# A change to a kernel

A Trainium2 kernel in raw Bass. Each change is traced through the code before it is run; then its result is given, and at the end why.

## The inputs

From the reference program:

~~~python
kernel_name = 'mk_decoder_preln_d2_seqx_r8_989d7f'
~~~

The reference program's inputs, by name, type and shape:

~~~text
x: float32 [64, 64, 128]
ctx_1024: float32 [64, 64, 128]
L0_attn_Wq: float32 [128, 128]
L0_attn_Wk: float32 [128, 128]
L0_attn_Wv: float32 [128, 128]
L0_attn_Wbeta: float32 [128, 4]
L0_attn_Wo: float32 [128, 128]
L0_attn_g_norm: float32 [32]
L0_xattn_Wq: float32 [128, 128]
L0_xattn_Wk: float32 [128, 128]
L0_xattn_Wv: float32 [128, 128]
L0_xattn_Wo: float32 [128, 128]
L0_ffn_Wqkv: float32 [6, 128, 3072]
L0_ffn_q_scale: float32 [6, 64]
L0_ffn_k_scale: float32 [6, 64]
L0_ffn_Wo: float32 [6, 1024, 128]
L0_ffn_ln_g: float32 [6, 128]
L0_ffn_ln_b: float32 [6, 128]
L0_ffn_W1: float32 [6, 128, 682]
L0_ffn_b1: float32 [6, 682]
L0_ffn_W2: float32 [6, 341, 128]
L0_ffn_b2: float32 [6, 128]
L1_attn_Wq: float32 [128, 128]
L1_attn_bq: float32 [128]
L1_attn_Wk: float32 [128, 128]
L1_attn_bk: float32 [128]
L1_attn_Wv: float32 [128, 128]
L1_attn_bv: float32 [128]
L1_attn_Wo: float32 [128, 128]
L1_attn_bo: float32 [128]
L1_xattn_Wi_w: float32 [8, 384]
L1_xattn_Wi_b: float32 [8]
L1_xattn_Wf_w: float32 [8, 384]
L1_xattn_Wf_b: float32 [8]
L1_xattn_gn_w: float32 [128]
L1_xattn_gn_b: float32 [128]
L1_ffn_gate: float32 [128, 16]
L1_ffn_W1: float32 [16, 128, 256]
L1_ffn_b1: float32 [16, 256]
L1_ffn_W2: float32 [16, 256, 128]
L1_ffn_b2: float32 [16, 128]
~~~

## The kernel

This version passes the check below. Parts that the changes do not touch are left out, as marked.

~~~python
from contextlib import ExitStack
import numpy as np
import concourse.bass as bass
from concourse import mybir
F32 = mybir.dt.float32
U32 = mybir.dt.uint32
BF = mybir.dt.bfloat16
ALU = mybir.AluOpType
ACT = mybir.ActivationFunctionType
AX = mybir.AxisListType.X
NT = 32
DEPTH = 6
DI = 341
BLK = [(0, 128), (128, 128), (256, 85)]
NEG = -2.0 ** 100
def shape_constants():
    c = {}
    i = np.arange(128)
    b, s = i // 64, i % 64
    same = b[:, None] == b[None, :]
    c["ident"] = np.eye(128)
    sh = np.zeros((128, 128))
# ... lines 23 to 34 left out
    c["id32"] = np.tile(np.eye(32), (4, 1))
# ... lines 36 to 41 left out
    half = np.arange(0, 64, 2, dtype=np.float32)
# ... lines 43 to 53 left out
    c["rotc"] = np.tile(np.concatenate([cq, ck], 1), (2, 1))
    c["rots"] = np.tile(np.concatenate([sq, sk], 1), (2, 1))
# ... lines 56 to 59 left out
    c["iota"] = np.tile(np.arange(16.0), (128, 1))
    return {k: np.ascontiguousarray(v, dtype=np.float32) for k, v in c.items()}
MARKS = {}
ENG = ("pe", "act", "dve", "pool")
AB_ORDER = {
# ... lines 65 to 70 left out
DE_ORDER = {
# ... lines 72 to 87 left out
EXPERTS = "ABCDEFGHIJKLMNOP"
C_ORDER = {
# ... lines 90 to 97 left out
NORM = ("d1", "d2", "d3", "d", "d4")
# ... lines 99 to 106 left out
SLOT = {"ab": 12.999, "c": 11.246, "de": 24.357}
BEGIN = {
# ... lines 109 to 112 left out
EMPTIED = {
    "1x": ("act x",), "1o": ("dve o",), "2tr": ("act tr",), "2o": ("dve o",),
}
for _h in "01":
    EMPTIED.update({"1q" + _h: ("dve q" + _h,), "1k" + _h: ("dve k" + _h,), "1v" + _h: ("act v" + _h,),
                    "1a" + _h: ("act a" + _h,), "1b" + _h: ("act b" + _h,), "1p" + _h: ("act p" + _h,)})
for _n in "012":
    EMPTIED.update({"2g" + _n: ("act g" + _n,), "2a" + _n: ("dve a" + _n,)})
AB_EMPTIED = {
    "X": ("act X",), "J": ("dve Q",), "T": ("act T",), "G": ("act D", "dve q"), "Z": ("act Z",), "W": ("act W",), "V": ("dve U",),
    "O": ("dve N",), "o": ("act o",), "w": ("dve w",), "x": ("act x",), "v": ("act v",), "q": ("act q",),
    "s": ("dve s0", "dve s1"), "p0": ("act p0",), "p1": ("act p1",), "u": ("dve n",), "t": ("act t",), "y": ("dve y",),
}
for _l in "1234":
    AB_EMPTIED.update({"a" + _l: ("act a" + _l,), "b" + _l: ("dve d" + _l,)})
AB_PAIRS = ("G", "s", "u")
DE_EMPTIED = {
    "X1": ("act X1",), "J": ("dve a", "dve v"), "T": ("act T",), "s": ("dve c0", "dve c1"), "p0": ("act p0",), "p1": ("act p1",),
    "u": ("dve n",), "t": ("act t",), "w": ("dve w",), "xc": ("act xc",), "g": ("dve ge",), "cs": ("dve cs",), "G": ("dve C",),
    "om": ("dve md",), "ct": ("act ct",), "av": ("dve hh",), "X3": ("act X3",), "g3": ("act x3",), "gT": ("act gT",),
    "b2": ("dve b2",),
}
for _x in EXPERTS:
    DE_EMPTIED.update({"h" + _x: ("act h" + _x, "act k" + _x), "o" + _x: ("dve x" + _x,)})
DE_PAIRS = ("s", "G", "u")
class Unit:
    def __init__(self, kind, stage, ring, base, **at):
        self.kind, self.stage, self.ring = kind, stage, ring
        self.base = dict(base)
        self.marks = MARKS[kind + "f" if at.get("last") or at.get("l") == 0 and kind == "C1" else kind]
        self.count = dict.fromkeys(ENG, 0)
        self.at = at
        for e in ENG:
            base[e] += len(self.marks[e])
    def on(self, e, mark):
        return f"{self.stage}_{e}{self.ring}", self.base[e] + self.marks[e].index(mark) + 1
    def name(self, e, mark, sems):
        assert self.marks[e][self.count[e]] == mark, (self.kind, e, mark, self.marks[e][self.count[e]])
        self.count[e] += 1
        return sems[f"{self.stage}_{e}{self.ring}"]
# ... lines 153 to 155 left out
    def __init__(self, eng, sems):
        self.eng, self.sems, self.got = eng, sems, {}
    def wait_ge(self, name, value):
        if self.got.get(name, 0) < value:
            self.eng.wait_ge(self.sems[name], value)
            self.got[name] = value
def ring_units(kinds, stage, rings):
    base = [dict.fromkeys(ENG, 0) for _ in range(rings)]
    out, before = [], [None] * rings
    for n, k in enumerate(kinds):
        if k is None:
            out.append(None)
            continue
        u = Unit(k[0], stage, n % rings, base[n % rings], **k[1])
        u.prev = before[n % rings]
        before[n % rings] = u
        out.append(u)
    return out
def build(nc, din, out, stages=("A", "B", "C", "D", "E", "F"), depth=DEPTH):
    with ExitStack() as ctx:
        def sb(name, shape, dt=F32):
            return ctx.enter_context(nc.sbuf_tensor(name, shape, dt))
        PS = [ctx.enter_context(nc.psum_tensor(f"ps{p}", [128, 1024], F32)) for p in range(4)]
        bank = [PS[i // 2][:, 512 * (i % 2):512 * (i % 2) + 512] for i in range(8)]
        x_sb = sb("x_sb", [128, NT, 128])
        y_sb = sb("y_sb", [128, NT, 128])
        c_sb = y_sb
        OF = 8192
        O1, O2, OQS = OF, OF + 682, OF + 1066
        WB = sb("WB", [128, OF + 1066 + 128])
        SETS = {
            "a": ("ident", "WA", "lev", "id32", "upd64", "WoA", "gA"),
            "b": ("XWq", "XWk", "XWv", "XWo", "causm", "hm8"),
            "c": ("shift", "bandm", "rotc", "rots", "lng", "lnb", "b1"),
            "d": ("upd", "id64", "hm16", "half", "caus01", "iota", "D_W", "D_b", "D_Wo", "D_bo", "E_W", "E_b", "E_gw", "E_gb", "F_gate", "F_b1", "F_b2"),
        }
        T = {n: sb("t_" + n, list(din[n].shape)) for names in SETS.values() for n in names}
        ident = T["ident"]
        halfn = sb("halfn", [128, 8])
        woA = sb("woA", [128, 128])
        rc = sb("rc", [128, 2, 2, 64])
        rs = sb("rs", [128, 2, 2, 64])
        XS = sb("XS", [128, 4, 128])
        BIG = sb("BIG", [128, 25600])
        BUF = [BIG[:, 6400 * p:6400 * p + 6400] for p in range(4)]
        V9 = [sb(f"V9{p}", [128, 16 * 9]) for p in range(4)]
        V17 = [sb(f"V17{p}", [128, 8 * 17]) for p in range(3)]
        xn_ = [sb(f"xn{p}", [128, 128]) for p in range(4)]
        st_ = [sb(f"st{p}", [128, 4, 6]) for p in range(8)]
        mv_ = [sb(f"mv{p}", [128, 4, 2]) for p in range(8)]
        sm_ = [sb(f"sm{p}", [128, 7, 32]) for p in range(8)]
        st0 = sb("stF", [128, 4, 6])
        mv0 = sb("mvF", [128, 4, 2])
        ui = sb("ui", [128, 2, 8], U32)
        def bc_mid(ap, n):
            return ap.unsqueeze(1).broadcast_to([ap.shape[0], n, ap.shape[1]])
        def bc(ap, n):
            return ap.unsqueeze(2).broadcast_to([ap.shape[0], ap.shape[1], n])
        def g64(ap):
            return ap.rearrange("p (g j) -> p g j", j=64)
        def v64(ap):
            return ap.rearrange("p (h d) -> p h d", d=64)
        def h3(ap):
            return ap.rearrange("p (h d) -> p h d", d=32)
        AB = ring_units([("AB", dict(t=t)) for t in range(NT)] if "A" in stages else [], "ab", 8)
# ... lines 221 to 229 left out
        CC = ring_units(kinds, "c", 12)
        uC1 = {(u.at["l"], u.at["t"]): u for u in CC if u and u.kind == "C1"}
        uC2 = {(u.at["l"], u.at["g"]): u for u in CC if u and u.kind == "C2"}
        DE = ring_units([("DE", dict(t=t)) for t in range(NT)] if "D" in stages else [], "de", 8)
        last1, last2 = uC1.get((depth - 1, NT - 1)), uC2.get((depth - 1, 7))
        def unit(seq, n):
            return seq[n] if 0 <= n < len(seq) else None
        def x_in(t):
            return f"x{t // 4}", 16
        def c1_x(t, stage):
            got = x_in(t)
            if AB:
                got = AB[t].on("dve", "y")
            if "C" < stage and uC2:
                got = uC2[(depth - 1, t // 4)].on("dve", "x")
            if "D" < stage and DE:
                got = DE[t].on("dve", "xP")
            return got
        def after_one(u):
            return [AB[29 + 2 * u.at["t"]].on("pe", "w")] if AB and u.at["l"] == 0 and u.at["t"] < 2 else []
        def after_two(u):
            if not AB or u.at["l"] or u.at["t"] > 2:
                return []
            return [[AB[31].on("pe", "w"), AB[30].on("pe", "y")], [AB[30].on("pe", "y"), AB[31].on("pe", "y")], [AB[31].on("pe", "y")]][u.at["t"]]
        names = [f"{s}_{e}{r}" for s, n in (("ab", 8), ("c", 12), ("de", 8)) for e in ENG for r in range(n)]
        names += [f"x{i}" for i in range(8)] + [f"c{i}" for i in range(8)] + ["k_" + s for s in SETS]
        names += ["wat0", "wat1", "wq", "wf", "wm1", "wm2", "out", "const", "rope", "ones", "prime", "half", "shift"]
        sems = {n: ctx.enter_context(nc.semaphore("s_" + n)) for n in names}
        block = ctx.enter_context(nc.Block())
        def qkv_free(l):
            return [uC1[(l, NT - 1)].on("pe", "o")]
        def ab_bufs(u):
            b, t = Tiles(), u.at["t"]
            one = BIG[:, 3200 * (t % 4):3200 * (t % 4) + 3200]
            two = BIG[:, 12800 + 3712 * (t % 3):16512 + 3712 * (t % 3)]
            b.xnA, b.xA, b.SQ, b.QKB, b.R = one[:, 0:128], one[:, 128:256], one[:, 256:512], one[:, 512:896], one[:, 896:1024]
            b.TT, b.QM, b.AT, b.CX, b.BT = one[:, 1024:1408], one[:, 1408:1664], one[:, 1664:1792], one[:, 1792:1920], one[:, 1920:2432]
            b.E, b.D, b.X, b.Z, b.W = (one[:, 2432 + 128 * i:2560 + 128 * i] for i in range(5))
            b.ON, b.oT = b.xnA, b.xA
            b.xnB, b.xc, b.On, b.OT = two[:, 0:128], two[:, 128:384], two[:, 3456:3584], two[:, 3584:3712]
            b.k4, b.qT = two[:, 384:896], two[:, 896:1024]
            b.P, b.PT = ([two[:, 1408 + 1024 * n + 512 * i:1920 + 1024 * n + 512 * i] for i in range(2)] for n in range(2))
            b.V9, b.sm, b.st, b.mv = V9[t % 4], sm_[t % 8], st_[t % 8], mv_[t % 8]
            return b
        def before(u, k):
            n = NT * u.at["l"] + u.at["t"] - k
            return uC1[(n // NT, n % NT)] if n >= 0 else None
        def c_bufs(u, h):
            b, n = Tiles(), 2 * (NT * u.at["l"] + u.at["t"]) + int(h)
            one = BIG[:, 2560 * (n % 4):2560 * (n % 4) + 2560]
            two = BIG[:, 10240 + 2048 * (n % 6):12288 + 2048 * (n % 6)]
            b.T1, b.T2, b.sq = one[:, 0:1024], one[:, 1024:2048], one[:, 2048:2560]
            b.qT, b.kT, b.VV, b.P = (two[:, 512 * i:512 * i + 512] for i in range(4))
            b.PT, b.OT = b.qT, b.kT
            return b
        def c_OT(u):
            n = 2 * (NT * u.at["l"] + u.at["t"]) % 6
            two = BIG[:, 10240 + 2048 * n:14336 + 2048 * n].rearrange("p (f c) -> p f c", f=2)
            return two[:, :, 512:1024].rearrange("p f (g c) -> p f g c", c=128)
        def c_xT(u):
            c = 25088 + 128 * (u.at["t"] % 4)
            return BIG[:, c:c + 128]
        def c2_bufs():
            b, buf = Tiles(), BIG[:, 22528:25088]
            b.xn, b.xT, b.hT = buf[:, 0:512], buf[:, 512:1024], buf[:, 1024:2560]
            return b
        def de_bufs(u):
            b, t = Tiles(), u.at["t"]
            one = BIG[:, 3968 * (t % 3):3968 * (t % 3) + 3968]
            two = BIG[:, 11904 + 2944 * (t % 3):14848 + 2944 * (t % 3)]
            three = BIG[:, 20736 + 1456 * (t % 2):22192 + 1456 * (t % 2)]
            b.xn1, b.xT1, b.qk, b.sq, b.qn = one[:, 0:128], one[:, 128:256], one[:, 256:512], one[:, 512:768], one[:, 768:1024]
            b.k4, b.qT, b.On, b.oT = one[:, 1024:1536], one[:, 1536:1664], one[:, 3712:3840], one[:, 3840:3968]
            b.P, b.PT = ([one[:, 1664 + 1024 * n + 512 * i:2176 + 1024 * n + 512 * i] for i in range(2)] for n in range(2))
            b.xn2, b.xc, b.k2 = two[:, 0:128], two[:, 128:384], two[:, 384:640]
            b.GB, b.Dm, b.C, b.CT = (two[:, 640 + 512 * i:1152 + 512 * i] for i in range(4))
            b.H, b.H2 = two[:, 2688:2816], two[:, 2816:2944]
            b.xn3, b.xT3, b.L, b.M, b.M2 = three[:, 0:128], three[:, 128:256], three[:, 1280:1296], three[:, 1296:1312], three[:, 1312:1328]
            b.hid, b.GT = [three[:, 256 + 256 * i:512 + 256 * i] for i in range(4)], three[0:16, 1328:1456]
            b.V9, b.V17, b.sm, b.st, b.mv, b.ui = V9[t % 4], V17[t % 3], sm_[t % 8], st_[t % 8], mv_[t % 8], ui[:, t % 2, :]
            return b
        def schedule(e):
            due = []
            for seq, order, stage in ((AB, AB_ORDER, "ab"), (CC, C_ORDER, "c"), (DE, DE_ORDER, "de")):
                items = [(o[:-1], int(o[-1])) for o in order[e].split()]
                for n in range(len(seq) + 10):
                    for j, (ph, lag) in enumerate(items):
                        u = unit(seq, n - lag)
                        if u and stage == "c" and (u.kind[1] != ph[0] or ph[1:] in NORM and u.at["l"]):
                            continue
                        if u:
                            due.append((BEGIN[stage][e] + SLOT[stage] * (n + j / len(items)), u, ph[1:] if stage == "c" else ph))
            return [d[1:] for d in sorted(due, key=lambda d: d[0])]
# ... lines 323 to 326 left out
        def take(u, ph, marks, wide, banks):
            nonlocal turn
            turn += turn % wide
            u.bank[ph], u.after[ph] = turn % banks, ()
            for i in range(wide):
                u.after[ph] += full[(turn + i) % banks]
                full[(turn + i) % banks] = tuple((u, *m.split()) for m in marks)
            turn += wide
        order = schedule("pe")
        places = [i for i, (u, ph) in enumerate(order) if u.stage == "c"]
        for i, (u, ph) in enumerate(order):
# ... lines 338 to 356 left out
        AB_READS = {"R": "J", "Q": "J", "q": "D", "d1": "b1", "d2": "b2", "d3": "b3", "d4": "b4", "U": "V", "N": "O", "w": "w",
                    "s0": "s", "s1": "s", "r": "u", "n": "u", "y": "y"}
        def twin(u, rows):
            return PS[u.bank["G"] // 2][rows, :].rearrange("p (k c) -> p k c", k=2)[:, :, 0:256].rearrange("p k (h c) -> p k h c", h=2)
        DE_READS = {"a": "J", "v": "J", "c0": "s", "c1": "s", "r": "u", "n": "u", "w": "w", "ge": "g", "cs": "cs", "md": "om",
# ... lines 362 to 364 left out
        def pair(u, c):
            return PS[u.bank["G"] // 2][:, :].rearrange("p (n c) -> p n c", n=2)[:, :, c:c + 256].rearrange("p n (g j) -> p n g j", j=64)
        def weighted(u):
            return PS[u.bank["u"] // 2][:, :].rearrange("p (n c) -> p n c", n=2)[:, :, 0:72].rearrange("p n (h d) -> p n h d", d=9)
        def program(ab, c1, c2, de, name):
            for u, ph in schedule(name):
                {"AB": ab, "C1": c1, "C2": c2, "DE": de}[u.kind](u, ph)
        @block.sync
        def _(eng):
# ... lines 374 to 376 left out
            def consts(s):
                for n in SETS[s]:
                    eng.dma_start(T[n][:, :], din[n]).then_inc(sems["k_" + s], 16)
# ... lines 380 to 388 left out
            def attn_weights(l):
                b = 4096 * (l % 2)
                eng.dma_start(WB[:, b:b + 3072], din["Wqkv"][l]).then_inc(sems[f"wat{l % 2}"], 16)
                eng.dma_start(WB[:, b + 3072:b + 4096].rearrange("p (g n) -> p g n", g=8),
                              din["Wo"][l].rearrange("(g p) n -> p g n", p=128)).then_inc(sems[f"wat{l % 2}"], 16)
                if l:
                    w.wait_ge("rope", 6 * l)
                eng.dma_start(WB[:, OQS:OQS + 128], din["qs"][l]).then_inc(sems["wq"], 16)
            def ffn_weights(l):
                eng.dma_start(WB[:, O1:O1 + 682], din["W1"][l]).then_inc(sems["wf"], 16)
                eng.dma_start(WB[85:86, O2 + 256:O2 + 384], din["b2r"][l]).then_inc(sems["wf"], 16)
                for i, (r0, n) in enumerate(BLK):
                    eng.dma_start(WB[0:n, O2 + 128 * i:O2 + 128 * i + 128], din["W2"][l, r0:r0 + n, :]).then_inc(sems["wf"], 16)
            def shift(l, g):
                for i in range(4):
                    w.wait_ge(*uC1[(l, 4 * g + i)].on("dve", "o"))
                if g or l:
                    w.wait_ge(*uC2[(l, g - 1) if g else (l - 1, 7)].on("dve", "tr"))
                for r in (0, 64):
                    eng.dma_start(XS[r + 1:r + 64, :, 64:128], y_sb[r:r + 63, 4 * g:4 * g + 4, 64:128]).then_inc(sems["shift"], 16)
            def context(i):
                w.wait_ge(*uC2[(depth - 1, i)].on("dve", "x"))
                eng.dma_start(c_sb[:, 4 * i:4 * i + 4, :], cv[:, 4 * i:4 * i + 4, :]).then_inc(sems[f"c{i}"], 16)
            def expert_weights_1():
                eng.dma_start(WB[:, 0:4096].rearrange("p (e h) -> p e h", e=16),
                              din["F_W1"].rearrange("e d h -> d e h")).then_inc(sems["wm1"], 16)
            def expert_weights_2():
                for i in range(8):
                    eng.dma_start(WB[:, 4096 + 512 * i:4608 + 512 * i].rearrange("p (e k d) -> p e k d", e=2, k=2),
                                  din["F_W2"][2 * i:2 * i + 2].rearrange("e (k p) d -> p e k d", p=128)).then_inc(sems["wm2"], 16)
            if "C" in stages:
                attn_weights(0)
# ... lines 421 to 458 left out
        def _(te):
            w = Waits(te, sems)
            def mm(o, l, r, start=True, stop=True, check=True):
                return te.matmul(o, l, r, start=start, stop=stop, skip_group_check=not check)
            def tr(o, i):
                n = i.shape[0]
                return te.transpose(o, i, ident[0:n, 0:n])
            def blocks16(dst, lhs, rhs):
                for h in range(4):
                    c = slice(32 * h, 32 * h + 32)
                    for q in range(4):
                        r = slice(32 * q, 32 * q + 32)
                        o = mm(dst[r, c], lhs[r, c], rhs[r, c])
                return o
            def pe_ab(u, ph):
# ... lines 474 to 476 left out
                K = bank[u.bank.get(ph, 0)]
# ... lines 478 to 489 left out
                elif ph in ("G", "D"):
                    half = "GD".index(ph)
                    w.wait_ge(*(u.on("pe", "G") if half else u.on("act", "T")))
                    K2 = [bank[u.bank["G"] + n] for n in range(2)]
                    qb, kT = b.TT[:, 0:256].rearrange("p (j c) -> p j c", j=2), b.TT[:, 256:384]
# ... lines 495 to 524 left out
                elif ph == "O":
                    w.wait_ge(*u.on("dve", "q"))
                    w.wait_ge(*u.on("dve", "U"))
                    for h in range(4):
                        c = slice(32 * h, 32 * h + 32)
                        for q in (slice(0, 64), slice(64, 128)):
                            o = mm(K[q, c], b.QM[q, 64 * h:64 * h + 64], b.Z[q, c])
                elif ph == "o":
                    w.wait_ge(*u.on("dve", "N"))
                    o = tr(K[:, 0:128], b.ON)
                elif ph == "w":
                    w.wait_ge(*u.on("act", "o"))
                    w.wait_ge("const", 3)
                    o = mm(K[:, 0:128], b.oT, woA[:, :])
                elif ph == "x":
                    w.wait_ge(f"c{t // 4}", 16)
# ... lines 541 to 550 left out
                    mm(K[:, 0:128], T["XWq"][:, :], b.xc[:, 0:128])
                    o = mm(K[:, 128:256], T["XWk"][:, :], b.xc[:, 128:256])
                elif ph == "s":
                    w.wait_ge(*u.on("act", "q"))
                    o = scores(u.bank[ph], b.qT, b.k4, 512)
                elif ph[0] == "p":
                    w.wait_ge(*u.on("act", "e" + ph[1]))
                    for i in range(4):
                        o = tr(K[:, 128 * i:128 * i + 128], b.P[int(ph[1])][:, 128 * i:128 * i + 128])
                elif ph == "u":
                    for m in ("v", "p0", "p1"):
                        w.wait_ge(*u.on("act", m))
                    o = weighted16(u.bank[ph], b.PT, b.V9)
                elif ph == "t":
                    w.wait_ge(*u.on("dve", "n"))
                    o = tr(K[:, 0:128], b.On)
                elif ph == "y":
                    w.wait_ge(*u.on("act", "t"))
                    o = mm(K[:, 0:128], b.OT, T["XWo"][:, :])
                o.then_inc(u.name("pe", ph, sems), 1)
            def scores(k, qT, km, n):
                def half(a, bb):
                    return a[:, 0:n].rearrange("p (i b c) -> p i b c", b=2, c=64)[:, :, bb, :]
                for bb in range(2):
                    for g in range(4):
                        r, par = slice(32 * g, 32 * g + 32), 64 * (g % 2)
                        o = mm(half(bank[k + g // 2][par:par + 64, :], bb), qT[r, 64 * bb:64 * bb + 64], half(km[r, :], bb))
                return o
            def weighted16(k, PT, V):
                for j in range(8):
                    c = 128 * (j % 4) + 64 * (j // 4)
                    for n in range(2):
                        for bb in range(2):
                            q, r, v = slice(64 * bb, 64 * bb + 64), slice(64 * (bb ^ n), 64 * (bb ^ n) + 64), 72 * n + 9 * j
                            o = mm(bank[k + n][r, 9 * j:9 * j + 9], PT[n][q, c:c + 64], V[q, v:v + 9])
                return o
            def pe_bank(u, ph):
                for v, e, m in u.after[ph]:
                    w.wait_ge(*v.on(e, m))
                return bank[u.bank[ph]] if ph in u.bank else None
            def half(hf, par):
                return slice(64 * (par ^ hf), 64 * (par ^ hf) + 64)
            def prime(h):
                w.wait_ge("k_a", 16 * len(SETS["a"]))
                for v, e, m in primed[h]:
                    w.wait_ge(*v.on(e, m))
                for i in range(4):
                    o = mm(bank[6 + h][:, 128 * i:128 * i + 128], ident[:, :], ident[:, :], start=(i == 0), stop=(i == 3))
                o.then_inc(sems["prime"], 1)
            def pe_c1(u, ph):
                l, t, h = u.at["l"], u.at["t"], ph[-1]
                K, b = pe_bank(u, ph), c_bufs(u, int(h) if h in "01" else 0)
                if ph == "x":
                    w.wait_ge("const", 3)
                    if l + t == 0:
                        prime(0)
                        prime(1)
                    if l == 0:
                        w.wait_ge(*u.on("dve", "d4"))
# ... lines 610 to 660 left out
            def pe_c2(u, ph):
# ... lines 662 to 668 left out
                elif ph[0] in "ga":
                    r0, m = BLK[int(ph[1])]
                    w.wait_ge("wf", 80 * (l + 1))
                    w.wait_ge(*u.on("act", "tr"))
                    c = O1 + r0 + (DI if ph[0] == "g" else 0)
# ... lines 674 to 683 left out
            def pe_de(u, ph):
# ... lines 685 to 687 left out
                K = bank[u.bank[ph]]
# ... lines 689 to 701 left out
                    o = scores(u.bank[ph], b.qT, b.k4, 512)
                elif ph in ("p0", "p1"):
                    w.wait_ge(*u.on("pool", "m" + ph[1]))
                    for i in range(4):
                        o = tr(K[:, 128 * i:128 * i + 128], b.P[int(ph[1])][:, 128 * i:128 * i + 128])
                elif ph == "u":
                    w.wait_ge(*u.on("dve", "v"))
                    for m in ("p0", "p1"):
                        w.wait_ge(*u.on("act", m))
                    o = weighted16(u.bank[ph], b.PT, b.V9)
                elif ph == "t":
                    w.wait_ge(*u.on("dve", "n"))
                    o = tr(K[:, 0:128], b.On)
                elif ph == "w":
                    w.wait_ge(*u.on("act", "t"))
                    o = mm(K[:, 0:128], b.oT, T["D_Wo"][:, :])
                elif ph == "xc":
                    w.wait_ge(f"c{t // 4}", c_again)
                    tr(K[:, 128:256], c_sb[:, t, :])
                    w.wait_ge(*u.on("dve", "xn2"))
                    o = tr(K[:, 0:128], b.xn2)
                elif ph == "g":
                    w.wait_ge(*u.on("act", "xc"))
                    xT, cT = b.xc[:, 0:128], b.xc[:, 128:256]
                    mm(K[:, 0:16], xT, T["E_W"][:, 0:16], stop=False)
# ... lines 727 to 765 left out
                elif ph[0] == "h":
                    c = 256 * EXPERTS.index(ph[1])
                    w.wait_ge("wm1", 16)
                    w.wait_ge(*u.on("act", "X3"))
                    mm(K[:, 0:128], WB[:, c:c + 128], b.xT3)
                    o = mm(K[:, 128:256], WB[:, c + 128:c + 256], b.xT3)
                elif ph[0] == "o":
                    e_ = EXPERTS.index(ph[1])
                    c = 4096 + 256 * e_
                    w.wait_ge("wm2", 128)
                    w.wait_ge(*u.on("act", "h" + ph[1]))
                    w.wait_ge(*u.on("act", "k" + ph[1]))
# ... lines 778 to 782 left out
        def _(se):
            w = Waits(se, sems)
            def copy(o, i):
                return se.activation(o, i, ACT.Copy)
            def act(o, i, f, bias=None, scale=None):
                kw = {}
                if bias is not None:
                    kw["bias"] = bias
                if scale is not None:
                    kw["scale"] = scale
                return se.activation(o, i, f, **kw)
            loaded = [None]
            def table(name):
                if loaded[0] != name:
                    se.preload_act_table_set(name)
                    loaded[0] = name
            table("natural_log_exp_and_others")
            w.wait_ge("k_a", 16 * len(SETS["a"]))
            def restore(o, K):
                copy(o[0:64, :], K[0:64, 0:128])
                copy(o[64:128, 0:64], K[64:128, 64:128])
                return copy(o[64:128, 64:128], K[64:128, 0:64])
            def act_ab(u, ph):
                b, sm = ab_bufs(u), ab_bufs(u).sm
                K = bank[u.bank[{"j": "J", "C": "G", "D": "G"}.get(ph, ph)]] if ph[0] != "e" else None
                if ph[0] == "e":
                    w.wait_ge(*u.on("pool", "u" + ph[1]))
                    o = act(b.P[int(ph[1])], b.P[int(ph[1])], ACT.Exp)
                else:
                    w.wait_ge(*u.on("pe", {"j": "J", "C": "D"}.get(ph, ph)))
                if ph == "X":
                    o = copy(b.xA, K[:, 0:128])
                elif ph == "J":
                    o = act(b.SQ, K[:, 0:256], ACT.Square)
                elif ph == "j":
                    o = act(sm[:, 1, 0:4], K[:, 384:388], ACT.Exp, scale=-1.0)
                elif ph == "T":
                    o = copy(b.TT, K[:, 0:384])
                elif ph == "D":
                    o = copy(b.AT.rearrange("p (k h c) -> p k h c", k=2, h=2), twin(u, slice(None))[:, :, :, 64:96])
                elif ph == "C":
                    for q in (slice(0, 32), slice(64, 96)):
                        o = copy(b.CX[q, :].rearrange("p (k h c) -> p k h c", k=2, h=2), twin(u, q)[:, :, :, 96:128])
                elif ph[0] == "a":
                    o = copy(b.X, K[:, 0:128])
                elif ph == "Z":
                    o = copy(b.Z, K[:, 0:128])
                elif ph == "W":
                    for q in (slice(32, 64), slice(96, 128)):
                        o = copy(b.W[q, :], K[q, 0:128])
                elif ph == "O":
                    o = act(b.SQ[:, 0:128], K[:, 0:128], ACT.Square)
                elif ph == "o":
                    o = copy(b.oT, K[:, 0:128])
                elif ph == "x":
                    o = copy(b.xc, K[:, 0:256])
                elif ph == "v":
                    w.wait_ge("const", 2)
                    o = copy(b.V9[:, :].rearrange("p (h d) -> p h d", d=9)[:, :, 0:8], K[:, 0:128].rearrange("p (h d) -> p h d", d=8))
                elif ph == "q":
                    w.wait_ge("k_b", 16 * len(SETS["b"]))
                    copy(b.qT, K[:, 0:128])
                    for i in range(4):
                        o = act(b.k4[:, 128 * i:128 * i + 128], K[:, 128:256], ACT.Copy, scale=T["hm8"][:, i:i + 1])
                elif ph[0] == "p":
                    o = copy(b.PT[int(ph[1])], K)
                elif ph == "t":
                    o = restore(b.OT, K)
                o.then_inc(u.name("act", ph, sems), 1)
            def act_c1(u, ph):
                h = ph[-1]
                b = c_bufs(u, int(h) if h in "01" else 0)
                K = None if ph in "eh" else bank[u.bank[{"o": "y", "f": "s"}.get(ph[0], ph[0]) + ph[1:]]]
                two, three, four = before(u, 2), before(u, 3), before(u, 4)
                if ph == "x":
                    w.wait_ge(*u.on("pe", "x"))
                    for m in ("q0", "q1", "k0", "k1", "v0", "v1") if four else ():
                        w.wait_ge(*four.on("pe", m))
                    copy(c_xT(u)[0:64, :], K[0:64, 0:128])
                    o = copy(g64(c_xT(u)[64:128, :])[:, :, 1:64], g64(K[64:128, 0:128])[:, :, 0:63])
                elif ph[0] in "qk":
                    w.wait_ge(*u.on("pe", ph))
# ... lines 865 to 905 left out
                elif ph[0] == "f":
# ... lines 907 to 909 left out
                    else:
                        w.wait_ge("prime", 1 + int(h))
                        w.wait_ge("k_c", 16 * len(SETS["c"]))
                    o = copy(g64(K), bc_mid(T["bandm"][:, :], 8))
# ... lines 914 to 920 left out
            def act_c2(u, ph):
# ... lines 922 to 932 left out
                elif ph[0] == "g":
# ... lines 934 to 936 left out
                    w.wait_ge(*u.on("pe", ph))
                    w.wait_ge("ones", 1)
                    o = act(b.hT[0:m, 512 * n:512 * n + 512], K[0:m, :], ACT.Gelu, bias=T["b1"][0:m, 6 * l + 3 + n:6 * l + 4 + n])
                o.then_inc(u.name("act", ph, sems), 1)
            def act_de(u, ph):
# ... lines 942 to 944 left out
                K = bank[u.bank[ph]] if ph in u.bank else None
# ... lines 946 to 957 left out
                elif ph == "ln":
                    w.wait_ge(*u.on("dve", "n0"))
                    o = act(sm[:, 5, 0:32], sm[:, 2, 0:32], ACT.Ln)
                elif ph == "lx":
                    w.wait_ge(*u.on("act", "ln"))
                    o = act(sm[:, 5, 0:32], sm[:, 5, 0:32], ACT.Exp, scale=-0.5)
                elif ph in ("e0", "e1"):
                    w.wait_ge(*u.on("dve", "c" + ph[1]))
                    o = act(b.P[int(ph[1])], b.P[int(ph[1])], ACT.Exp, scale=0.25 / 1.5)
                elif ph in ("p0", "p1"):
                    o = copy(b.PT[int(ph[1])], K)
                elif ph == "t":
                    o = restore(b.oT, K)
                elif ph == "xc":
                    w.wait_ge("k_d", 16 * len(SETS["d"]))
                    copy(b.xc, K[:, 0:256])
                    for i in range(2):
                        o = act(b.k2[:, 128 * i:128 * i + 128], K[:, 128:256], ACT.Copy, scale=T["hm16"][:, i:i + 1])
                elif ph == "vc":
                    w.wait_ge(f"c{t // 4}", c_again)
                    w.wait_ge("const", 2)
                    if t >= 3:
                        w.wait_ge(*DE[t - 3].on("pe", "av"))
                    o = copy(b.V17[:, :].rearrange("p (h d) -> p h d", d=17)[:, :, 0:16], c_sb[:, t, :].rearrange("p (h d) -> p h d", d=16))
                elif ph == "g1":
# ... lines 983 to 1015 left out
        def _(ve):
            w = Waits(ve, sems)
            def tt(o, a, b, op):
                return ve.tensor_tensor(o, a, b, op)
            def ts(o, a, s1, s2, op0, op1=None):
                if op1 is None:
                    return ve.tensor_scalar(o, a, s1, None, op0)
                return ve.tensor_scalar(o, a, s1, s2, op0, op1)
            def stt(o, a, s, b, op0, op1):
                return ve.scalar_tensor_tensor(out=o, in0=a, scalar=s, in1=b, op0=op0, op1=op1)
            def red(o, a, op, negate=False):
                return ve.tensor_reduce(o, a, AX, op, negate=negate)
            w.wait_ge("k_a", 16 * len(SETS["a"]))
            w.wait_ge("const", 2)
            ts(woA[:, :], T["WoA"][:, :], T["gA"][:, 0:1], None, ALU.mult).then_inc(sems["const"], 1)
            def dve_ab(u, ph):
                t, b, sm = u.at["t"], ab_bufs(u), ab_bufs(u).sm
                x = x_sb[:, t, :]
                K = bank[u.bank[AB_READS[ph].replace("D", "G")]] if ph in AB_READS else None
# ... lines 1035 to 1044 left out
                elif ph in ("ag", "ag2"):
                    w.wait_ge(*u.on("dve", "st" + ph[2:]))
                    o = ve.bn_aggr(b.mv[:, 0, :], b.st[:, 0, :])
                elif ph in ("ep", "ep2"):
# ... lines 1049 to 1089 left out
                elif ph in ("t0", "t1", "t2", "t3"):
                    w.wait_ge(*u.on("dve", "e" if ph == "t0" else "d" + ph[1]))
                    o = ve.transpose(b.D, b.E) if ph == "t0" else ve.transpose(b.E, b.D)
                elif ph in ("d1", "d2", "d3"):
                    o = tt(b.D, b.D, K[:, 0:128], ALU.subtract)
                elif ph == "d4":
                    o = tt(b.E, b.E, K[:, 0:128], ALU.subtract)
                elif ph == "U":
                    w.wait_ge(*u.on("act", "Z"))
                    for r in (slice(32, 64), slice(96, 128)):
                        o = tt(b.Z[r, :], b.Z[r, :], K[r, 0:128], ALU.subtract)
                elif ph == "so":
# ... lines 1102 to 1108 left out
                    o = tt(h3(b.ON), h3(K[:, 0:128]), bc(sm[:, 2, 8:12], 32), ALU.mult)
                elif ph in ("w", "y"):
                    o = tt(x, x, K[:, 0:128], ALU.add)
                elif ph in ("s0", "s1"):
                    n = int(ph[1])
                    o = stt(g64(b.P[n]), g64(bank[u.bank["s"] + n]), 1.0 / float(np.sqrt(8.0)), bc_mid(T["causm"][:, :], 8),
                            ALU.mult, ALU.add)
                elif ph in ("m0", "m1"):
                    n = int(ph[1])
                    w.wait_ge(*u.on("dve", f"s{n}"))
                    o = red(sm[:, 3, 8 * n:8 * n + 8], g64(b.P[n]), ALU.max)
                elif ph == "r":
                    o = ve.reciprocal(sm[:, 4, 0:16].rearrange("p (n h) -> p n h", n=2), weighted(u)[:, :, :, 8])
                elif ph == "n":
                    w.wait_ge(*u.on("dve", "r"))
                    o = tt(b.On.rearrange("p (n h d) -> p n h d", n=2, d=8), weighted(u)[:, :, :, 0:8],
                           sm[:, 4, 0:16].rearrange("p (n h) -> p n h", n=2).unsqueeze(3).broadcast_to([128, 2, 8, 8]), ALU.mult)
                o.then_inc(u.name("dve", ph, sems), 1)
            def dve_c1(u, ph):
                l, t, h = u.at["l"], u.at["t"], ph[-1]
                sm = sm_[t % 4]
                if ph in NORM:
                    p = t % 4
                    if ph == "d1":
                        w.wait_ge(*c1_x(t, "C"))
                        w.wait_ge(f"c{t // 4}", 16)
                        o = ve.bn_stats(st0[:, p, :], x_sb[:, t, :])
                    elif ph == "d2":
                        w.wait_ge(*u.on("dve", "d1"))
                        o = ve.bn_aggr(mv0[:, p, :], st0[:, p, :])
                    elif ph == "d3":
                        w.wait_ge(*u.on("dve", "d2"))
                        o = ts(sm_[p][:, 0, 16:17], mv0[:, p, 1:2], 1e-5, None, ALU.add)
                    else:
                        w.wait_ge(*u.on("pool", "d"))
                        o = ts(y_sb[:, t, :], x_sb[:, t, :], mv0[:, p, 0:1], sm_[p][:, 0, 17:18], ALU.subtract, ALU.mult)
                elif ph[0] == "n":
                    for m in ("r0", "r1", "l0", "l1"):
# ... lines 1147 to 1151 left out
                else:
# ... lines 1153 to 1155 left out
                    s8 = 16 * int(h) + 8 * a
                    m8 = slice(8 * int(h), 8 * int(h) + 8)
                    if ph[0] in "qk":
                        K = bank[u.bank[ph]]
                        c = slice(512 * a, 512 * a + 512)
                        w.wait_ge(*u.on("act", ph))
                        w.wait_ge("rope", 6 * (l + 1))
                        if two:
                            w.wait_ge(*two.on("pe", "a" + h))
# ... lines 1165 to 1189 left out
            def dve_c2(u, ph):
                l, g = u.at["l"], u.at["g"]
                b, st, mv, sm = c2_bufs(), st_[4], mv_[4], sm_[4]
                if ph == "sh":
                    w.wait_ge(*u.on("act", "sh"))
                    w.wait_ge("shift", 32 * (8 * l + g + 1))
                    w.wait_ge("ones", 1)
                    if AB and l + g == 0:
                        w.wait_ge(*AB[28].on("dve", "y"))
# ... lines 1199 to 1232 left out
            def dve_de(u, ph):
                t, b, sm = u.at["t"], de_bufs(u), de_bufs(u).sm
                x = x_sb[:, t, :]
                if ph in DE_READS:
                    w.wait_ge(*u.on("pe", DE_READS[ph]))
                    K = bank[u.bank[DE_READS[ph]]]
# ... lines 1239 to 1252 left out
                elif ph in ("ag1", "ag2", "ag3"):
                    w.wait_ge(*u.on("dve", "st" + ph[2]))
                    o = ve.bn_aggr(b.mv[:, 0, :], b.st[:, 0, :])
                elif ph in ("ep1", "ep2", "ep3"):
# ... lines 1257 to 1277 left out
                elif ph == "v":
                    w.wait_ge("const", 2)
                    o = tt(v9[:, :, 0:8], K[:, 256:384].rearrange("p (h d) -> p h d", d=8),
                           T["D_b"][:, 256:384].rearrange("p (h d) -> p h d", d=8), ALU.add)
# ... lines 1282 to 1409 left out
                elif ph == "gr":
                    w.wait_ge(*u.on("dve", "gm"))
                    o = ve.reciprocal(sm[:, 4, 2:3], sm[:, 4, 1:2])
                elif ph == "gg":
                    w.wait_ge(*u.on("dve", "gr"))
# ... lines 1415 to 1421 left out
                    o = stt(x, K[:, 0:128], b.M[:, e_:e_ + 1], x, ALU.mult, ALU.add)
                o.then_inc(u.name("dve", ph, sems), 1)
            program(dve_ab, dve_c1, dve_c2, dve_de, "dve")
        @block.gpsimd
        def _(pe_):
            w = Waits(pe_, sems)
            def tt(o, a, b, op):
                return pe_.tensor_tensor(o, a, b, op)
            def inv_root(o, a, n):
                return pe_.tensor_tensor(o, a, halfn[:, 0:n], ALU.pow)
            pe_.memset(halfn[:, :], -0.5)
            for p in range(4):
                o = pe_.memset(V9[p][:, :], 1.0)
            for p in range(3):
                pe_.memset(V17[p][:, :], 1.0)
            o = pe_.memset(g64(BIG[:, 25088:25600])[:, :, 0], 0.0)
            o.then_inc(sems["const"], 2)
            w.wait_ge("const", 2)
            for r in (0, 64):
                pe_.memset(XS[r:r + 1, :, 64:128], 0.0)
            pe_.memset(c2_bufs().hT[64:96, 1024:1536], 1.0).then_inc(sems["ones"], 1)
            w.wait_ge("ones", 1)
            def pool_ab(u, ph):
                b, sm = ab_bufs(u), ab_bufs(u).sm
                if ph in ("pw", "pw2"):
                    w.wait_ge(*u.on("dve", "ep" + ph[2:]))
                    o = inv_root(sm[:, 0, 8:9], sm[:, 0, 0:1], 1)
                elif ph == "rn":
# ... lines 1450 to 1458 left out
                elif ph[0] == "u":
                    n = int(ph[1])
                    w.wait_ge(*u.on("dve", f"m{n}"))
                    o = tt(g64(b.P[n]), g64(b.P[n]), bc(sm[:, 3, 8 * n:8 * n + 8], 64), ALU.subtract)
                o.then_inc(u.name("pool", ph, sems), 1)
            def rope_table(l, i):
                if i == 0:
                    w.wait_ge("wq", 16 * (l + 1))
                    w.wait_ge("k_c", 16 * len(SETS["c"]))
                    if l >= 2:
# ... lines 1469 to 1474 left out
                else:
                    c = 32 * (n - 1)
                    o = tt(rs[:, l % 2, a, c:c + 32], T["rots"][:, 64 * a + c:64 * a + c + 32], qsv[:, a, 32 - c:64 - c], ALU.mult)
                o.then_inc(sems["rope"], 1)
            def pool_c1(u, ph):
                l, t, h = u.at["l"], u.at["t"], ph[-1]
# ... lines 1481 to 1504 left out
            def pool_c2(u, ph):
                w.wait_ge(*u.on("dve", "ep"))
                inv_root(sm_[4][:, 0, 8:12], sm_[4][:, 0, 0:4], 4).then_inc(u.name("pool", ph, sems), 1)
            def pool_de(u, ph):
                b, sm = de_bufs(u), de_bufs(u).sm
# ... lines 1510 to 1512 left out
                elif ph == "bo":
                    if u.at["t"] == 0:
                        w.wait_ge("k_d", 16 * len(SETS["d"]))
                        pe_.tensor_scalar(T["D_bo"][:, :], T["D_bo"][:, :], 0.5, None, ALU.mult).then_inc(sems["half"], 1)
                        w.wait_ge("half", 1)
                    w.wait_ge(*u.on("dve", "xn1"))
                    x = x_sb[:, u.at["t"], :]
                    o = tt(x, x, T["D_bo"][:, :], ALU.add)
                elif ph in ("m0", "m1"):
                    P = b.P[int(ph[1])]
# ... lines 1523 to 1541 left out
def layout(inp):
# ... lines 1543 to 1548 left out
    d["gA"] = np.tile(f["L0_attn_g_norm"], 4).reshape(128, 1)
# ... lines 1550 to 1581 left out
def kernel(**inputs):
# ... lines 1583 to 1587 left out
    for name, a in layout(inputs).items():
        arrays[f"in_{name}"] = a
        din[name] = nc.dram_tensor(f"in_{name}", a.shape, _mybir.dt.from_np(a.dtype), kind="ExternalInput").ap()
    out = nc.dram_tensor("out_0", (4096, 128), F32, kind="ExternalOutput").ap()
# ... lines 1592 to 1595 left out
~~~

## The check

Each version is built for the chip and then run in the instruction-level simulator with its race detector on. The run must end, and the outputs must be finite and agree with the reference within bounds. A version can fail by a data race, a semaphore race, a deadlock, NaN or inf, wrong values, a read of memory that it has not written, or a refusal by the build. The simulator fills memory that was never written with NaN and refuses most reads of bytes that still belong to an earlier tile. The race detector takes semaphore waits and drains, with what follows from them, as order. Queue order serves between TensorE's matmuls and transposes, except in the row-tile case below; on another engine it does not order a compute instruction's write after an earlier compute instruction's read, whatever the distance. It also counts as data races, when nothing orders them, two engines on one PSUM bank and 32-partition quadrant, reads included; two matmuls from different row tiles of one tiling mode into one bank and quadrant; and two Pool instructions in which different Q7 cores both read or both write the same 16 partitions, the cores being counted from each operand's start partition. A wait on an engine's compute instruction covers its earlier compute instructions. Most reads of SBUF or PSUM bytes last written under another tensor's name are refused, padding included.

## Change 1, to the kernel above

~~~diff
--- before.py
+++ after.py
@@ -125,7 +125,7 @@
 }
 for _l in "1234":
     AB_EMPTIED.update({"a" + _l: ("act a" + _l,), "b" + _l: ("dve d" + _l,)})
-AB_PAIRS = ("G", "s", "u")
+AB_PAIRS = ("G", "s")
 DE_EMPTIED = {
     "X1": ("act X1",), "J": ("dve a", "dve v"), "T": ("act T",), "s": ("dve c0", "dve c1"), "p0": ("act p0",), "p1": ("act p1",),
     "u": ("dve n",), "t": ("act t",), "w": ("dve w",), "xc": ("act xc",), "g": ("dve ge",), "cs": ("dve cs",), "G": ("dve C",),
@@ -199,6 +199,7 @@
         BIG = sb("BIG", [128, 25600])
         BUF = [BIG[:, 6400 * p:6400 * p + 6400] for p in range(4)]
         V9 = [sb(f"V9{p}", [128, 16 * 9]) for p in range(4)]
+        V18 = [sb(f"V18{p}", [128, 16 * 18]) for p in range(4)]
         V17 = [sb(f"V17{p}", [128, 8 * 17]) for p in range(3)]
         xn_ = [sb(f"xn{p}", [128, 128]) for p in range(4)]
         st_ = [sb(f"st{p}", [128, 4, 6]) for p in range(8)]
@@ -253,7 +254,7 @@
             return [[AB[31].on("pe", "w"), AB[30].on("pe", "y")], [AB[30].on("pe", "y"), AB[31].on("pe", "y")], [AB[31].on("pe", "y")]][u.at["t"]]
         names = [f"{s}_{e}{r}" for s, n in (("ab", 8), ("c", 12), ("de", 8)) for e in ENG for r in range(n)]
         names += [f"x{i}" for i in range(8)] + [f"c{i}" for i in range(8)] + ["k_" + s for s in SETS]
-        names += ["wat0", "wat1", "wq", "wf", "wm1", "wm2", "out", "const", "rope", "ones", "prime", "half", "shift"]
+        names += ["wat0", "wat1", "wq", "wf", "wm1", "wm2", "out", "const", "rope", "ones", "blank", "prime", "half", "shift"]
         sems = {n: ctx.enter_context(nc.semaphore("s_" + n)) for n in names}
         block = ctx.enter_context(nc.Block())
         def qkv_free(l):
@@ -269,7 +270,7 @@
             b.xnB, b.xc, b.On, b.OT = two[:, 0:128], two[:, 128:384], two[:, 3456:3584], two[:, 3584:3712]
             b.k4, b.qT = two[:, 384:896], two[:, 896:1024]
             b.P, b.PT = ([two[:, 1408 + 1024 * n + 512 * i:1920 + 1024 * n + 512 * i] for i in range(2)] for n in range(2))
-            b.V9, b.sm, b.st, b.mv = V9[t % 4], sm_[t % 8], st_[t % 8], mv_[t % 8]
+            b.V9, b.sm, b.st, b.mv = V18[t % 4], sm_[t % 8], st_[t % 8], mv_[t % 8]
             return b
         def before(u, k):
             n = NT * u.at["l"] + u.at["t"] - k
@@ -560,10 +561,10 @@
                 elif ph == "u":
                     for m in ("v", "p0", "p1"):
                         w.wait_ge(*u.on("act", m))
-                    o = weighted16(u.bank[ph], b.PT, b.V9)
+                    o = weighted_wide(K, b.PT, b.V9)
                 elif ph == "t":
                     w.wait_ge(*u.on("dve", "n"))
-                    o = tr(K[:, 0:128], b.On)
+                    o = unturn_wide(K, b.On)
                 elif ph == "y":
                     w.wait_ge(*u.on("act", "t"))
                     o = mm(K[:, 0:128], b.OT, T["XWo"][:, :])
@@ -575,6 +576,24 @@
                     for g in range(4):
                         r, par = slice(32 * g, 32 * g + 32), 64 * (g % 2)
                         o = mm(half(bank[k + g // 2][par:par + 64, :], bb), qT[r, 64 * bb:64 * bb + 64], half(km[r, :], bb))
+                return o
+            def unturn(K, On):
+                for n in range(2):
+                    for bb in range(2):
+                        r, c = slice(64 * (bb ^ n), 64 * (bb ^ n) + 64), slice(64 * n, 64 * n + 64)
+                        o = mm(K[c, 64 * bb:64 * bb + 64], On[r, c], ident[r, r])
+                return o
+            def weighted_wide(K, PT, V):
+                for j in range(8):
+                    c = 128 * (j % 4) + 64 * (j // 4)
+                    for n in range(2):
+                        o = mm(K[64 * n:64 * n + 64, 18 * j:18 * j + 18], PT[n][:, c:c + 64], V[:, 144 * n + 18 * j:144 * n + 18 * j + 18])
+                return o
+            def unturn_wide(K, On):
+                for bb in range(2):
+                    for n in range(2):
+                        r, c = slice(64 * n, 64 * n + 64), slice(64 * bb, 64 * bb + 64)
+                        o = mm(K[r, c], On[r, c], ident[r, r])
                 return o
             def weighted16(k, PT, V):
                 for j in range(8):
@@ -711,7 +730,7 @@
                     o = weighted16(u.bank[ph], b.PT, b.V9)
                 elif ph == "t":
                     w.wait_ge(*u.on("dve", "n"))
-                    o = tr(K[:, 0:128], b.On)
+                    o = unturn(K, b.On)
                 elif ph == "w":
                     w.wait_ge(*u.on("act", "t"))
                     o = mm(K[:, 0:128], b.oT, T["D_Wo"][:, :])
@@ -798,10 +817,6 @@
                     loaded[0] = name
             table("natural_log_exp_and_others")
             w.wait_ge("k_a", 16 * len(SETS["a"]))
-            def restore(o, K):
-                copy(o[0:64, :], K[0:64, 0:128])
-                copy(o[64:128, 0:64], K[64:128, 64:128])
-                return copy(o[64:128, 64:128], K[64:128, 0:64])
             def act_ab(u, ph):
                 b, sm = ab_bufs(u), ab_bufs(u).sm
                 K = bank[u.bank[{"j": "J", "C": "G", "D": "G"}.get(ph, ph)]] if ph[0] != "e" else None
@@ -838,7 +853,9 @@
                     o = copy(b.xc, K[:, 0:256])
                 elif ph == "v":
                     w.wait_ge("const", 2)
-                    o = copy(b.V9[:, :].rearrange("p (h d) -> p h d", d=9)[:, :, 0:8], K[:, 0:128].rearrange("p (h d) -> p h d", d=8))
+                    for n in range(2):
+                        r = slice(64 * n, 64 * n + 64)
+                        o = copy(b.V9[r, :].rearrange("p (h n d) -> p h n d", n=2, d=9)[:, :, n, 0:8], K[r, 0:128].rearrange("p (h d) -> p h d", d=8))
                 elif ph == "q":
                     w.wait_ge("k_b", 16 * len(SETS["b"]))
                     copy(b.qT, K[:, 0:128])
@@ -847,7 +864,7 @@
                 elif ph[0] == "p":
                     o = copy(b.PT[int(ph[1])], K)
                 elif ph == "t":
-                    o = restore(b.OT, K)
+                    o = copy(b.OT, K[:, 0:128])
                 o.then_inc(u.name("act", ph, sems), 1)
             def act_c1(u, ph):
                 h = ph[-1]
@@ -967,7 +984,7 @@
                 elif ph in ("p0", "p1"):
                     o = copy(b.PT[int(ph[1])], K)
                 elif ph == "t":
-                    o = restore(b.oT, K)
+                    o = copy(b.oT, K[:, 0:128])
                 elif ph == "xc":
                     w.wait_ge("k_d", 16 * len(SETS["d"]))
                     copy(b.xc, K[:, 0:256])
@@ -1118,10 +1135,10 @@
                     w.wait_ge(*u.on("dve", f"s{n}"))
                     o = red(sm[:, 3, 8 * n:8 * n + 8], g64(b.P[n]), ALU.max)
                 elif ph == "r":
-                    o = ve.reciprocal(sm[:, 4, 0:16].rearrange("p (n h) -> p n h", n=2), weighted(u)[:, :, :, 8])
+                    o = ve.reciprocal(sm[:, 4, 0:16].rearrange("p (n h) -> p n h", n=2), K[:, 0:144].rearrange("p (h n d) -> p n h d", n=2, d=9)[:, :, :, 8])
                 elif ph == "n":
                     w.wait_ge(*u.on("dve", "r"))
-                    o = tt(b.On.rearrange("p (n h d) -> p n h d", n=2, d=8), weighted(u)[:, :, :, 0:8],
+                    o = tt(b.On.rearrange("p (n h d) -> p n h d", n=2, d=8), K[:, 0:144].rearrange("p (h n d) -> p n h d", n=2, d=9)[:, :, :, 0:8],
                            sm[:, 4, 0:16].rearrange("p (n h) -> p n h", n=2).unsqueeze(3).broadcast_to([128, 2, 8, 8]), ALU.mult)
                 o.then_inc(u.name("dve", ph, sems), 1)
             def dve_c1(u, ph):
@@ -1431,10 +1448,16 @@
                 return pe_.tensor_tensor(o, a, halfn[:, 0:n], ALU.pow)
             pe_.memset(halfn[:, :], -0.5)
             for p in range(4):
-                o = pe_.memset(V9[p][:, :], 1.0)
+                pe_.memset(V9[p][:, :], 1.0)
             for p in range(3):
                 pe_.memset(V17[p][:, :], 1.0)
-            o = pe_.memset(g64(BIG[:, 25088:25600])[:, :, 0], 0.0)
+            pe_.memset(g64(BIG[:, 25088:25600])[:, :, 0], 0.0)
+            for p in range(4):
+                pe_.memset(V18[p][:, :], 0.0).then_inc(sems["blank"], 1)
+            w.wait_ge("blank", 4)
+            for n in range(2):
+                for p in range(4):
+                    o = pe_.memset(V18[p][64 * n:64 * n + 64, :].rearrange("p (h n d) -> p h n d", n=2, d=9)[:, :, n, 8], 1.0)
             o.then_inc(sems["const"], 2)
             w.wait_ge("const", 2)
             for r in (0, 64):
~~~

### Trace

Step 1. The diff in order.
- `AB_PAIRS` loses "u": the AB phase u takes one bank, not two.
- New `V18`, four SBUF tensors [128, 288]; new semaphore "blank"; `b.V9` of AB now names `V18[t % 4]`.
- `pe_ab` u calls `weighted_wide(K, b.PT, b.V9)`; `pe_ab` t calls `unturn_wide`.
- New `unturn`, `weighted_wide`, `unturn_wide`; `pe_de` t calls `unturn`.
- `restore` is removed; act t in AB and DE copies `K[:, 0:128]` whole.
- act v writes two halves of V18.
- dve r and n of AB read `K[:, 0:144]` instead of `weighted(u)`.
- Pool: V18 is zeroed, "blank" reaches 4, eight strided memsets of 1.0 follow, and the last one increments const by 2.

Step 2. Bank allocation for AB u. Do all readers stay in the single bank? `weighted_wide` writes columns 0 to 143 of K = `bank[u.bank["u"]]`. DVE takes K from `AB_READS` "r": "u" and "n": "u", the same bank. `EMPTIED` for u stays "dve n". The allocator lines that consult the pairs are partly left out, but no printed AB line uses `bank + 1` for u any more. The count of 144 fp32 fits in 512.

Step 3. V18 initialization. Zeroing writes 128 partitions of each tensor, each adding 1 to "blank"; `w.wait_ge("blank", 4)` needs all four. The ones memsets for n=1 start at partition 64, so Q7 core assignment shifts against the zeroing memset. The Trainium skill's GPSIMD page says consecutive Pool instructions are no barrier between cores; the wait on 4 supplies the order. The n=0 and n=1 writes are on disjoint partitions. `o` is the last memset and carries const += 2. Act v waits for const 2, which covers the earlier Pool instructions. The old V9 and V17 memsets precede it too, so DE keeps its ones.

Step 4. Act v layout. 288 = 16 heads x 2 x 9. For n=0, rows 0 to 63 receive block 0, d 0 to 7; for n=1, rows 64 to 127 receive block 1. Off-batch blocks stay 0, and column 8 of the own block stays 1. The increment is on the second copy, and a wait on it covers the first. The V18 ring is 4 deep, as V9 was, and PE u still waits for act v, p0 and p1.

Step 5. `weighted_wide` by hand. From `scores`, P[n] has rows (par, query) and columns (i, b, key), so PT[n] has partitions (b, key) and columns 128*i + 64*par + query. With j=0, c=0; j=3, c=384; j=7, c=448. V columns are 144n+18j: for n=1, j=7 that is 270 to 287, the end of the tensor. The output row is 64n+query, and column 18j+9b+d is head 8n+j of batch b. Zero blocks remove the other batch. Do these matmuls clash on row tiles? All contract over 128 partitions, a single row tile, and n picks output partitions 0-63 or 64-127. Each is its own start/stop group, with nothing accumulated.

Step 6. DVE r and n. `K[:, 0:144]` as (h n d) with n=2, d=9 gives h=8; view [128, 2, 8], element 8 being the row sum. sm[:, 4, 0:16] holds (batch, head). On[64n+query, 64b+8j+d] results. All 128 rows and 144 columns have been written, so the reciprocals see no stale PSUM. One PSUM tensor input each is legal.

Step 7. `unturn_wide`. Trips: (bb=0,n=0): On[0:64, 0:64] to K[0:64, 0:64]; (0,1): On[64:128, 0:64] to K[64:128, 0:64]; (1,0): On[0:64, 64:128] to K[0:64, 64:128]; (1,1): On[64:128, 64:128] to K[64:128, 64:128]. Channel 64n+8j+d lands at column 64b+query, which is what `OT` needs. Row tile 0 writes quadrants 0 and 1 only; row tile 64 writes quadrants 2 and 3 only. Different row tiles never meet in a quadrant.

Step 8. `unturn`, used by DE. DE keeps `weighted16`, so On[64*(b^n)+query, 64n+8j+d] holds head 8n+j of batch b. Trips of `o = mm(K[c, 64 * bb:64 * bb + 64], On[r, c], ident[r, r])`:
- n=0, bb=0: r = 0:64, output K[0:64, 0:64].
- n=0, bb=1: r = 64:128, output K[0:64, 64:128].
- n=1, bb=0: r = 64:128, output K[64:128, 0:64].
- n=1, bb=1: r = 0:64, output K[64:128, 64:128].
Values land correctly: channel 64n+.., column 64b+query. The question is the tiles. The first two have operands starting at partition 0 and partition 64 with 64 rows each, so they are two row tiles of the 64-row mode, yet both write K partitions 0 to 63, quadrants 0 and 1 of one bank. The last two do the same in quadrants 2 and 3. Disjoint columns do not help, since the Trainium skill's PSUM page says two TensorE writes from different row tiles of one tiling mode into one bank and quadrant collide, and software must order them.

Step 9. Does any line order them? The waits, `w.wait_ge(*u.on("dve", "n"))` the last of them, come before all four; only the last matmul has `then_inc`. Queue order does not serve across row tiles of one tiling mode in one bank and quadrant. By comparison `weighted16` sends bb=0 to (bank k, rows 0) and (bank k+1, rows 64), and bb=1 to the complements, so its row tiles never share a quadrant of a bank. The former `tr(K[:, 0:128], b.On)` was one full-height operation. The conflict is therefore new and occurs for every DE tile.

Step 10. Removed `restore`. The full copies in act t match the new layouts of steps 7 and 8, and no wait went with the removed function.

Step 11. Space. V18 adds 4 x 288 x 4 = 4608 bytes per partition. The total depends on constant shapes in `layout`, left out, so the sum cannot be formed.

Step 12. Weighing. The AB part traces clean, with Pool's strided ones closed by the "blank" wait. The certain fault is the DE `unturn`: unordered matmuls from row tiles 0 and 64 into the same bank and quadrants, on every schedule. Values would be right otherwise, so a data race report is forecast. A lack of SBUF space is only a remote alternative.

Verdict before the run: it fails with a data race (chance of passing: 4 in 100).

### Result

The version failed with a data race.

~~~text
PsumBankConflict: PSUM bank conflict (core 0): PE WRITE(ps2) and the earlier PE WRITE(ps2) both use PSUM bank 5, partitions 0-31, and nothing orders them: the earlier instruction is PE instruction #28337 and engine PE is only synchronized with PE instructions through #28335. PSUM collision: two Tensor Engine matmuls from different row tiles (stationary operands at SBUF partitions 0 and 64, tiling mode 64x64) write the same PSUM bank quadrant (partitions 0-63 and 0-63) without ordering. The PE array runs different row tiles of one tiling mode concurrently; on trn2 this is NRT error 1004 (PSUM_COLLISION) at 4 or more fp32 columns per matmul and silently wrong sums at 1-2 columns.
Prior Instruction I-34567 :  PE Matmult wait:S[s_de_dve0]>=13 out=[dt.float32@ps2_set+512:[[1024, 64], [1, 64]]] in=[dt.float32@t_ident_set:[[128, 64], [1, 64]], dt.float32@BIG_set+3712:[[25600, 64], [1, 64]]] start_tensor_calc=True stop_tensor_calc=True tile_size=(64, 64) tile_position=(0, 0) 
Current Instruction I-34568 :  PE Matmult out=[dt.float32@ps2_set+576:[[1024, 64], [1, 64]]] in=[dt.float32@t_ident_set+8256:[[128, 64], [1, 64]], dt.float32@BIG_set+1642112:[[25600, 64], [1, 64]]] start_tensor_calc=True stop_tensor_calc=True tile_size=(64, 64) tile_position=(64, 0) 
~~~

## Trying a fix

Steps 8 and 9 found this fault. Instructions I-34567 and I-34568 are the n=0 trips of `unturn`: tile positions (0, 0) and (64, 0), both on partitions 0-63 of bank 5. A repair must order them or use one row tile; contracting all 128 rows against `ident[:, r]` does the latter.

~~~diff
--- before.py
+++ after.py
@@ -582,5 +582,5 @@
                     for bb in range(2):
                         r, c = slice(64 * (bb ^ n), 64 * (bb ^ n) + 64), slice(64 * n, 64 * n + 64)
-                        o = mm(K[c, 64 * bb:64 * bb + 64], On[r, c], ident[r, r])
+                        o = mm(K[c, 64 * bb:64 * bb + 64], On[:, c], ident[:, r])
                 return o
             def weighted_wide(K, PT, V):
~~~

All four matmuls now contract over 128 partitions, as in `weighted_wide`, so no two row tiles meet and queue order serves. The columns `r` of `ident` are zero in the other 64 rows, which leaves exactly the wanted values; those rows of `On` are written and finite, and the wait on dve n covers them. No space or semaphore count changes. The main risk is a later DE or value fault that the early stop hid, but the traced layouts agree. Chance of passing: 91 in 100.

The patched version passed the check.

The pass confirms that one row tile in `unturn` removes the race and leaves the values within bounds; it was not run on a chip. This cures the fault, with no wait added. The change stays whole. "must order them or use one row tile" is too narrow: separate banks would also do. That `On` is fully written rested on left-out lines of DE phase n. The AB hunks were not tested alone.

## Why change 1 failed

The Trainium skill's PSUM page gives the deciding rule: TensorE writes from different row tiles of one tiling mode may not go unordered into one bank and quadrant, and disjoint columns do not help. Before the change, `tr(K[:, 0:128], b.On)` used a single row tile, and `restore` did the swap on ScalarE.

A chip would be harmed too: that page measured error 1004 at 4 or more fp32 columns per matmul, and each matmul here has 64.

The trace in hindsight. The forecast was right, and steps 8 and 9 decided it. The second pair of step 8, on partitions 64 to 127, breaks the same rule but is not reported, since the run stopped at the first.

Step 2 names the wrong table: `EMPTIED` has no entry "u", and the entry meant, "dve n", stands in `AB_EMPTIED`. Step 2 also rested partly on the left-out allocator lines, and step 8's claim that the values land right on the left-out DE phase n; the patched version's pass supports both. Step 11's open doubt about space is settled: the program built and reached the simulator. The AB hunks stand unchanged in the patched version, which supports steps 3 to 7.

To carry over. When a whole-height transpose is split into matmuls on 64-row slices, list for each one the operand's start partition and the output's bank and quadrants. Different row tiles of one tiling mode must not write one bank and quadrant with only queue order between them, even at disjoint columns.
